# A change to a kernel

A Trainium2 kernel in Tile for eight cores. Each change is traced through the code before it is run; then its result is given, and at the end why.

## The inputs

From the reference program:

~~~python
kernel_name = 'mk_cond_resid_d1_seqx_r2_696c7f'
~~~

The reference program's inputs, by name, type and shape, before any split over the cores:

~~~text
x: bfloat16 [4, 1024, 512]
cond_256: bfloat16 [4, 128]
L0_cond_Wq: bfloat16 [512, 512]
L0_cond_Wk: bfloat16 [512, 512]
L0_cond_Wv: bfloat16 [512, 512]
L0_cond_Wo: bfloat16 [512, 512]
L0_cond_g1w: bfloat16 [512, 128]
L0_cond_g1b: bfloat16 [512]
L0_cond_b1w: bfloat16 [512, 128]
L0_cond_b1b: bfloat16 [512]
L0_cond_g2w: bfloat16 [512, 128]
L0_cond_g2b: bfloat16 [512]
L0_cond_b2w: bfloat16 [512, 128]
L0_cond_b2b: bfloat16 [512]
L0_cond_gate_w: bfloat16 [2048, 512]
L0_cond_hid_w: bfloat16 [2048, 512]
L0_cond_out_w: bfloat16 [512, 2048]
~~~

## The kernel

This version passes the check below.

~~~python
from contextlib import ExitStack
import concourse.bass as bass
from concourse import mybir
from concourse.libnrt import (
    PhysicalAddress,
    get_dma_mask_from_physical,
    logical_to_physical_core_id,
)
from concourse.masks import make_identity
from concourse.kernels.custom_comms.operand import DstId, remote_transfer
BF = mybir.dt.bfloat16
F32 = mybir.dt.float32
ALU = mybir.AluOpType
ACTF = mybir.ActivationFunctionType
ET = mybir.EngineType
P = 128
SC = 32.0 ** -0.5
EPS = 1e-6
REC_LO, REC_HI = 1e-18, 1e18
I32 = mybir.dt.int32
SLOTS = (0, 1, 4, 5, 2, 3, 6, 7)
def input_shard_spec():
    eight = ("core_a", "core_b", "hbm")
    return {
        "x": (("core_a", "core_b"), None, None),
        "cond_256": (("core_a", "core_b"), None),
        "L0_cond_Wq": ("hbm", None),
        "L0_cond_Wk": ("hbm", None),
        "L0_cond_Wv": ("hbm", None),
        "L0_cond_gate_w": (eight, None),
        "L0_cond_hid_w": (eight, None),
        "L0_cond_out_w": (None, eight),
    }
def phys(arm, rank):
    base = arm.logical - arm.logical % 8
    return logical_to_physical_core_id(base + rank, arm.node_id_4, trn_type="TRN2")
def route(arm, rank):
    dst = phys(arm, rank)
    return PhysicalAddress.from_phys(dst, node_id=arm.node_id_4), get_dma_mask_from_physical(arm.pa.phys, dst)
def kernel(tc, ins, outs):
    nc = tc.nc
    W = {k[len("L0_cond_"):]: v for k, v in ins.items() if k.startswith("L0_cond_")}
    x, cond = ins["x"], ins["cond_256"]
    orow = outs[0][:, :, :].rearrange("b (h q) d -> (b h) q d", h=2)
    with ExitStack() as stack:
        stack.enter_context(tc.manual_schedule(engines={ET.PE, ET.Activation, ET.DVE, ET.Pool}))
        cp = stack.enter_context(tc.sbuf_pool(name="const", bufs=1))
        wp = stack.enter_context(tc.sbuf_pool(name="work", bufs=2))
        fb = stack.enter_context(tc.sbuf_pool(name="fb", bufs=1))
        early_ctx = tc.sbuf_pool(name="early", bufs=1)
        ep = early_ctx.__enter__()
        pre_ctx = tc.psum_pool(name="pre", bufs=7)
        pp = pre_ctx.__enter__()
        every = cp.tile([P, 8, 3072], BF, name="every")
        PIECES = [(0, 2, 0, 512), (2, 1, 0, 512), (3, 1, 0, 256), (3, 1, 256, 512)]
        gats = {pc: cp.tile([P, 8, pc[1], pc[3] - pc[2]], BF, name=f"gat{i}") for i, pc in enumerate(PIECES)}
        ofull = [cp.tile([P, 2, 2, 256], BF, name=f"ofull{b}") for b in range(2)]
        mine = ep.tile([P, 3072], BF, name="mine")
        xs = ep.tile([P, 8, 512], BF, name="xs")
        gw = cp.tile([P, 4, 4, P], BF, name="gw")
        gb = cp.tile([P, 4, 4], BF, name="gb")
        tcol = cp.tile([P, 1], BF, name="tcol")
        wq = ep.tile([P, 2, 512], BF, name="wq")
        wk = ep.tile([P, 2, 512], BF, name="wk")
        wv = ep.tile([P, 2, 512], BF, name="wv")
        wg = ep.tile([P, 2, 512], BF, name="wg")
        wh = ep.tile([P, 2, 512], BF, name="wh")
        wd = ep.tile([P, 4, 256], BF, name="wd")
        wo = cp.tile([P, 4, 512], BF, name="wo")
        xo = cp.tile([P, 4, 512], BF, name="xo")
        ld = nc.sync.dma_start
        def xload(a):
            ld(out=xs[:, a:a + 2, :], in_=x[0, a * P:(a + 2) * P, :].rearrange("(t p) d -> p t d", p=P))
        def condload(i, n):
            ld(out=gw[:, i], in_=W[n + "w"].rearrange("(p c) t -> p c t", p=P))
            ld(out=gb[:, i], in_=W[n + "b"].rearrange("(p c) -> p c", p=P))
        def wload(t, n):
            ld(out=t[:], in_=W[n].rearrange("(a p) d -> p a d", p=P))
        xload(0)
        xload(4)
        ld(out=tcol[:], in_=cond[0, :].rearrange("(p o) -> p o", o=1))
        condload(0, "g1")
        condload(1, "b1")
        wload(wk, "Wk")
        wload(wq, "Wq")
        xload(2)
        xload(6)
        wload(wv, "Wv")
        wload(wg, "gate_w")
        wload(wh, "hid_w")
        wload(wd, "out_w")
        wload(wo, "Wo")
        condload(2, "g2")
        condload(3, "b2")
        pid = nc.sync.partition_id()
        own0 = nc.sync.snap((pid % 2) * 512)
        ld(out=xo[:], in_=x[0, bass.ds(own0, 512), :].rearrange("(t p) d -> p t d", p=P))
        ident = cp.tile([P, P], BF, name="ident")
        nhalf = cp.tile([P, 8], F32, name="nhalf")
        warm = cp.tile([P, 1], F32, name="warm")
        hot = cp.tile([P, 512], BF, name="hot")
        nc.vector.memset(hot[:], 0.0)
        vv = cp.tile([P, 8, 8, 33], BF, name="vv")
        nc.vector.memset(warm[:], 0.0)
        nc.scalar.activation(warm[:], warm[:], ACTF.Exp)
        nc.gpsimd.memset(nhalf[:], -0.5)
        make_identity(nc, ident[:])
        nc.gpsimd.memset(vv[:, :, :, 32:33], 1.0)
        ms = cp.tile([P, 8], F32, name="ms")
        rs = cp.tile([P, 8], F32, name="rs")
        xr = ep.tile([P, 8, 512], BF, name="xr")
        xnT = ep.tile([P, 4, 1024], BF, name="xnT")
        gbv = cp.tile([P, 4, 4], F32, name="gbv")
        gT = [cp.tile([P, 8, P], BF, name=f"gT{i}") for i in range(2)]
        wqT = ep.tile([P, 4, 256], BF, name="wqT")
        wkT = ep.tile([P, 4, 256], BF, name="wkT")
        wvT = ep.tile([P, 4, 256], BF, name="wvT")
        woT = cp.tile([P, 4, 512], BF, name="woT")
        qT = cp.tile([P, 2, 1024], BF, name="qT")
        kT = cp.tile([P, 2, 1024], BF, name="kT")
        def rms(ssq, rstd, n):
            v = wp.tile([P, 8], F32, name="rmsv")
            nc.vector.tensor_scalar(v[:, :n], ssq, 1.0 / 512, EPS, ALU.mult, ALU.add)
            nc.gpsimd.tensor_tensor(rstd, v[:, :n], nhalf[:, :n], ALU.pow)
        def sumsq(a):
            junk = wp.tile([P, 512], BF, name="junk")
            nc.scalar.activation(junk[:], xs[:, a], ACTF.Square, accum_out=ms[:, a:a + 1])
            junk = wp.tile([P, 512], BF, name="junkv")
            nc.vector.tensor_tensor_reduce(junk[:], xs[:, a + 1], xs[:, a + 1], 1.0, 0.0, ALU.mult, ALU.add, ms[:, a + 1:a + 2])
            rms(ms[:, a:a + 2], rs[:, a:a + 2], 2)
        def rescale(a):
            for t in (a, a + 1):
                nc.vector.tensor_scalar(xr[:, t], xs[:, t], rs[:, t:t + 1], None, ALU.mult)
        def copy(eng, dst, src):
            (nc.vector.tensor_copy if eng == "v" else nc.scalar.copy)(dst, src)
        def wtrans_group(pool, tag, dst, src, na, b0, per, eng, stride=False):
            pt = pool.tile([P, per, na * P], BF, name=tag)
            for b in range(per):
                for a in range(na):
                    s = src[:, a, b0 + b::4] if stride else src[:, a, (b0 + b) * P:(b0 + b + 1) * P]
                    nc.tensor.transpose(pt[:, b, a * P:(a + 1) * P], s, ident[:])
            copy(eng, dst[:, b0:b0 + per, :], pt[:])
        def cond_trans(pool, tag, i0, eng):
            pt = pool.tile([P, 8, P], BF, name=tag)
            for i in range(2):
                for c in range(4):
                    nc.tensor.transpose(pt[:, i * 4 + c], gw[:, i0 + i, c], ident[:])
            copy(eng, gT[i0 // 2][:], pt[:])
        def cond_mm(pool, tag, i0):
            pv = pool.tile([P, 8], F32, name=tag)
            for j in range(8):
                nc.tensor.matmul(pv[:, j:j + 1], gT[i0 // 2][:, j], tcol[:], start=j == 0, stop=True, skip_group_check=True)
            nc.vector.tensor_tensor(gbv[:, i0:i0 + 2].rearrange("p i c -> p (i c)"), pv[:],
                                    gb[:, i0:i0 + 2].rearrange("p i c -> p (i c)"), ALU.add)
        def affine(c, hb, src, eng):
            dst = xnT[:, c, hb * 512:(hb + 1) * 512]
            if eng == "a":
                nc.scalar.activation(dst, src, ACTF.Identity, bias=gbv[:, 1, c:c + 1], scale=gbv[:, 0, c:c + 1])
            else:
                nc.vector.tensor_scalar(dst, src, gbv[:, 0, c:c + 1], gbv[:, 1, c:c + 1], ALU.mult, ALU.add)
        def proj_mm(ps, w, quad, tb_, c):
            nc.tensor.matmul(ps[:], w[:, c, quad * P:(quad + 1) * P], xnT[:, c, tb_ * 512:(tb_ + 1) * 512], start=c == 0, stop=c == 3)
        def run(g):
            for _ in g:
                pass
        hpt = pp.tile([P, 512], F32, name="heat", bufs=1)
        def heat(n):
            for _ in range(n):
                nc.tensor.matmul(hpt[:], hot[:, 0:P], hot[:], start=True, stop=True)
        heat(10)
        sumsq(0)
        sumsq(4)
        rescale(0)
        rescale(4)
        pts = [pp.tile([P, 512], BF, name="pre") for c in range(4)]
        def xt(hs):
            for c in range(4):
                for s in (2 * hs, 2 * hs + 1):
                    nc.tensor.transpose(pts[c][:, s * P:(s + 1) * P], xr[:, SLOTS[s], c::4], ident[:])
        cond_trans(pp, "pre", 0, "a")
        xt(0)
        wtrans_group(pp, "pre", wkT, wk, 2, 0, 4, "a", True)
        xt(1)
        cond_mm(pp, "pre", 0)
        wtrans_group(pp, "pre", wqT, wq, 2, 0, 4, "a", True)
        for c in range(4):
            affine(c, 0, pts[c][:], "v")
        def sq_act(a):
            junk = wp.tile([P, 512], BF, name="junk")
            nc.scalar.activation(junk[:], xs[:, a], ACTF.Square, accum_out=ms[:, a:a + 1])
        def sq_dve(a):
            junk = wp.tile([P, 512], BF, name="junkv")
            nc.vector.tensor_tensor_reduce(junk[:], xs[:, a], xs[:, a], 1.0, 0.0, ALU.mult, ALU.add, ms[:, a:a + 1])
        sq_act(2)
        sq_act(6)
        sq_act(7)
        sq_dve(3)
        rms(ms[:, 2:4], rs[:, 2:4], 2)
        heat(2)
        psk = pp.tile([P, 512], F32, name="pre")
        for c in range(4):
            proj_mm(psk, wkT, 0, 0, c)
            if c < 3:
                heat(1)
        copy("v", kT[:, 0, 0:512], psk[:])
        psq = pp.tile([P, 512], F32, name="pre")
        for c in range(4):
            proj_mm(psq, wqT, 0, 0, c)
        copy("a", qT[:, 0, 0:512], psq[:])
        rms(ms[:, 6:8], rs[:, 6:8], 2)
        rescale(2)
        wtrans_group(pp, "pre", wvT, wv, 2, 0, 4, "v", True)
        rescale(6)
        heat(2)
        for gt in gats.values():
            nc.gpsimd.memzero(gt[:])
        pre_ctx.__exit__(None, None, None)
        pss = stack.enter_context(tc.psum_pool(name="ps_s", bufs=2, reuse_waits="tile"))
        psa = stack.enter_context(tc.psum_pool(name="ps_acc", bufs=2, reuse_waits="tile"))
        psm = stack.enter_context(tc.psum_pool(name="ps_mm", bufs=2, reuse_waits="tile"))
        cc = stack.enter_context(tc.collective(
            replica_groups=[list(range(8))],
            shared_outs=[every[:], ofull[0][:], ofull[1][:]] + [gt[:] for gt in gats.values()], sems=7))
        state = {}
        ob = [cp.tile([P, 4, 256], BF, name=f"ob{b}") for b in range(2)]
        recs = [cp.tile([P, 4, 8], F32, name=f"recs{b}") for b in range(2)]
        cnt = cp.tile([P, 2], BF, name="cnt")
        ones = cp.tile([P, 1], BF, name="ones")
        nc.gpsimd.memset(ones[:], 1.0)
        flag = cp.tile([1, 2], I32, name="flag")
        ms2 = cp.tile([P, 4], F32, name="ms2")
        rs2 = cp.tile([P, 4], F32, name="rs2")
        SEM = 0.2
        now = {"pe": 0.0, "act": 0.0, "dve": 0.0, "pool": 0.0}
        at = {}
        banks = [0.0, 0.0]
        nbank = [0]
        def op(eng, dur, ready=0.0):
            now[eng] = max(now[eng], ready) + dur
            return now[eng] + SEM
        def bank():
            return banks[nbank[0] % 2]
        def take(release):
            banks[nbank[0] % 2] = release
            nbank[0] += 1
        def proj(dst, w, quad, tb_, key):
            yield max(bank(), at["x", tb_]), 0.53
            ps = psm.tile([P, 512], F32, name="mm")
            for c in range(4):
                proj_mm(ps, w, quad, tb_, c)
                if c == 1:
                    op("pe", 0.53, max(bank(), at["x", tb_]))
                    yield now["pe"], 0.53
            nc.vector.tensor_copy(dst[:, quad, tb_ * 512:(tb_ + 1) * 512], ps[:])
            at[key, quad, tb_] = op("dve", 0.6, op("pe", 0.53))
            take(at[key, quad, tb_])
        def vproj(s):
            yield max(bank(), at["x", s // 4]), 0.53
            ps = psm.tile([P, 2, 256], F32, name="mm")
            for i in range(2):
                for c in range(4):
                    nc.tensor.matmul(ps[:, i], xnT[:, c, (s + i) * P:(s + i + 1) * P], wvT[:, c, :], start=c == 0, stop=c == 3)
                if i == 0:
                    op("pe", 0.53, max(bank(), at["x", s // 4]))
                    yield now["pe"], 0.53
            nc.vector.tensor_copy(vv[:, s:s + 2, :, 0:32], ps[:].rearrange("p s (h d) -> p s h d", h=8))
            at["v", s] = at["v", s + 1] = op("dve", 0.6, op("pe", 0.53))
            take(at["v", s])
        def wtrans(dst, src, na, b0, per, stride):
            yield bank(), 0.56
            wtrans_group(psm, "mm", dst, src, na, b0, per, "v", stride)
            take(op("dve", 0.6, op("pe", 0.56, bank())))
        def filler_a():
            for hc in range(2):
                yield max(bank(), at["xr"]), 0.56
                pt = psm.tile([P, 2, 512], BF, name="mm")
                for c in (2 * hc, 2 * hc + 1):
                    for s in range(4):
                        nc.tensor.transpose(pt[:, c % 2, s * P:(s + 1) * P], xr[:, SLOTS[4 + s], c::4], ident[:])
                e = op("pe", 0.56, max(bank(), at["xr"]))
                for c in (2 * hc, 2 * hc + 1):
                    affine(c, 1, pt[:, c % 2], "v")
                    at["x", 1] = op("dve", 0.45, e)
                take(at["x", 1])
            yield from vproj(0)
            yield from proj(kT, wkT, 0, 1, "k")
            yield from vproj(2)
            yield from vproj(4)
            yield from vproj(6)
            yield from proj(kT, wkT, 1, 0, "k")
            yield from proj(qT, wqT, 1, 0, "q")
            at["easy"] = 0.0
            yield from proj(kT, wkT, 1, 1, "k")
            mv = mine[:].rearrange("p (w k h) -> p w k h", w=3, k=4)
            yield from wtrans(mv[:, 0], wg, 2, 0, 4, True)
            yield from wtrans(mv[:, 1], wh, 2, 0, 4, True)
            yield from wtrans(mine[:, 2048:3072].rearrange("p (k h) -> p k h", k=2), wd, 4, 0, 2, False)
            state["inc"] = cc.remote_dma_broadcast_einops(every[:], mine[:], remote_sem=cc.sems[0], repeat="R p f -> S p R f")
            at["every"] = now["dve"] + 22.0
            for quad in range(2):
                yield from proj(qT, wqT, quad, 1, "q")
            at["early"] = 0.0
            at["late"] = 0.0
            for b0 in (0, 2):
                yield from wtrans(woT, wo, 4, b0, 2, False)
            yield bank(), 0.56
            cond_trans(psm, "mm", 2, "v")
            e = op("dve", 0.6, op("pe", 0.56, bank()))
            take(e)
            yield max(bank(), e), 0.1
            cond_mm(psm, "mm", 2)
            take(op("dve", 0.1, op("pe", 0.1, max(bank(), e))))
        class Source:
            def __init__(self):
                self.q = []
                self.head = None
            def add(self, g):
                self.q.append(g)
            def peek(self):
                while self.head is None and self.q:
                    self.head = next(self.q[0], None)
                    if self.head is None:
                        self.q.pop(0)
                return self.head
            def emit(self):
                self.peek()
                self.head = next(self.q[0], None)
                if self.head is None:
                    self.q.pop(0)
        fill, urgent, hcs = Source(), Source(), Source()
        pre = [Source(), Source()]
        outb = [Source(), Source()]
        units = [(b, 2 * q + i, m) for b in range(2) for q in range(2) for m in range(8) for i in range(2)]
        Sx, accs = {}, {}
        def emit_qk(u):
            b, p, m = u
            quad = p // 2
            S = pss.tile([P, 2, 512], F32, name="S")
            for i in range(2):
                h = 2 * p + i
                r = slice(32 * (h % 4), 32 * (h % 4) + 32)
                nc.tensor.matmul(S[:, i], kT[r, quad, m * P:(m + 1) * P], qT[r, quad, b * 512:(b + 1) * 512], start=True, stop=True)
            e = op("pe", 0.3, max(at["q", quad, b], at["k", quad, m // 4], at.get(("S", p % 2), 0.0)))
            pT = wp.tile([P, 2, 512], BF, name="pT", bufs=8)
            nc.scalar.activation(pT[:], S[:], ACTF.Exp, scale=SC)
            Sx[u] = pT
            at["S", p % 2] = at["exp", u] = op("act", 0.904, e)
        def emit_pv(u):
            b, p, m = u
            if m == 0:
                accs[p] = psa.tile([P, 512], F32, name="acc")[:, 0:264].rearrange("p (k d) -> p k d", k=8)
            acc, pT = accs[p], Sx.pop(u)
            for i in range(2):
                for t in range(4):
                    k = i * 4 + t
                    nc.tensor.matmul(acc[:, k], pT[:, i, t * P:(t + 1) * P], vv[:, m, 2 * p + i], start=(m == 0 and k == 0), stop=m == 7, skip_group_check=True)
            e = op("pe", 0.25, max(at["exp", u], at["v", m], at.get(("acc", p % 2), 0.0) if m == 0 else 0.0))
            if m == 7:
                rec = recs[b][:, p]
                nc.vector.reciprocal(rec, acc[:, :, 32])
                op("dve", 0.2, e)
                if p == 3:
                    guard_count(b)
                    at["cnt", b] = op("dve", 0.3)
                dst = ob[b][:, :, p * 64:(p + 1) * 64].rearrange("p t (i d) -> p i t d", i=2)
                nc.vector.tensor_tensor(
                    dst, acc[:, :, 0:32].rearrange("p (i t) d -> p i t d", i=2),
                    rec.rearrange("p (i t) -> p i t", i=2).unsqueeze(3).to_broadcast([P, 2, 4, 32]), ALU.mult)
                at["acc", p % 2] = op("dve", 0.45)
        qF = qT[:].rearrange("p a l -> p (a l)")
        kF = kT[:].rearrange("p a l -> p (a l)")
        vF = vv[:].rearrange("p m h d -> p (m h d)")
        oF = [o[:].rearrange("p t d -> p (t d)") for o in ob]
        GENG = mybir.ALL_ENGINES
        def guard_count(b):
            t = wp.tile([P, 32], F32, name="gt")
            r = recs[b][:].rearrange("p a k -> p (a k)")
            nc.vector.tensor_scalar(t[:], r, REC_LO, None, ALU.is_ge)
            nc.vector.scalar_tensor_tensor(t[:], r, REC_HI, t[:], ALU.is_le, ALU.mult, accum_out=cnt[:, b:b + 1])
        def guard_flag(b):
            ps = psm.tile([1, 1], F32, name="mm")
            nc.tensor.matmul(ps[:], cnt[:, b:b + 1], ones[:], start=True, stop=True)
            nc.vector.tensor_copy(flag[:, b:b + 1], ps[:])
        def guard(b):
            v = nc.values_load(flag[:, b:b + 1], engines=GENG, min_val=0, max_val=4096)
            with tc.If(v < 4096, preferred_fallthrough_block=False):
                with tc.For_i(0, 2) as quad:
                    with tc.For_i(0, 4) as t:
                        for j in range(4):
                            r = slice(32 * j, 32 * j + 32)
                            kz = fb.tile([P, 1024], BF, name="kz")
                            nc.vector.memset(kz[:], 0.0)
                            nc.vector.tensor_copy(kz[r, :], kF[r, bass.ds(quad * 1024, 1024)])
                            mx = fb.tile([P, 8], F32, name="fmx")
                            pT = fb.tile([P, 2, 512], BF, name="fp")
                            S = [psm.tile([P, 512], F32, name="mm") for _ in range(2)]
                            for i in range(2):
                                nc.tensor.matmul(S[i][:], qF[:, bass.ds(quad * 1024 + t * P + b * 512, P)],
                                                 kz[:, i * 512:(i + 1) * 512], start=True, stop=True)
                                nc.vector.reduce_max(mx[:, i:i + 1], S[i][:], axis=mybir.AxisListType.X)
                            nc.vector.tensor_tensor(mx[:, 2:3], mx[:, 0:1], mx[:, 1:2], ALU.max)
                            nc.vector.tensor_scalar(mx[:, 3:4], mx[:, 2:3], -SC, None, ALU.mult)
                            for i in range(2):
                                nc.scalar.activation(pT[:, i], S[i][:], ACTF.Exp, bias=mx[:, 3:4], scale=SC, accum_out=mx[:, 4 + i:5 + i])
                            nc.vector.tensor_tensor(mx[:, 6:7], mx[:, 4:5], mx[:, 5:6], ALU.add)
                            nc.vector.reciprocal(mx[:, 7:8], mx[:, 6:7])
                            pt = psm.tile([P, 8, P], BF, name="mm")
                            for m in range(8):
                                nc.tensor.transpose(pt[:, m], pT[:, m // 4, (m % 4) * P:(m % 4 + 1) * P], ident[:])
                            pn = fb.tile([P, 2, 512], BF, name="fn")
                            nc.vector.tensor_copy(pn[:].rearrange("p i q -> p (i q)"), pt[:].rearrange("p m q -> p (m q)"))
                            po = psm.tile([P, 32], F32, name="mm")
                            for m in range(8):
                                nc.tensor.matmul(po[:], pn[:, m // 4, (m % 4) * P:(m % 4 + 1) * P],
                                                 vF[:, bass.ds(quad * 132 + m * 264 + j * 33, 32)], start=m == 0, stop=m == 7)
                            nc.vector.tensor_scalar(oF[b][:, bass.ds(t * 256 + quad * P + j * 32, 32)], po[:], mx[:, 7:8], None, ALU.mult)
        def exchange(b):
            for arm in tc.SwitchCoreId([ET.Pool], n=256):
                s = arm.logical % 2
                tr = []
                for d in range(2):
                    pa, mask = route(arm, arm.logical % 8 - s + d)
                    tr.append(remote_transfer(
                        dst_ids=[DstId(rid=pa.rid, pnc=pa.pnc)], dma_engine_mask=mask & (0xFF00 if d else 0xFF),
                        remote_sem=cc.sems[1 + b].sem, src=ob[b][:, 2 * d:2 * d + 2, :], dst=ofull[b][:, s]))
                cc.remote_dma_fused(tr)
        late = {}
        def guarded(b):
            at["flag"] = 0.0
            yield max(bank(), at["cnt", b] + (0.0 if b else 0.8)), 0.1
            del at["flag"]
            guard_flag(b)
            e = op("dve", 0.1, op("pe", 0.1, max(bank(), at["cnt", b])))
            take(e)
            yield e, 1.5
            guard(b)
            for eng in ("pe", "act", "dve"):
                op(eng, 1.2, e)
            exchange(b)
            at["o", b] = now["pe"] + 3.0
            if b:
                pre[0].add(chain(1, (0,)))
            else:
                fill.add(chain(0, (0, 1)))
        def out_T(b):
            cc.wait_inc(cc.sems[1 + b], 16, acquire=[ofull[b][:]])
            yield max(bank(), at["o", b]), 0.56
            oT = late["oT", b] = late["lp"].tile([P, 4, 256], BF, name="oT")
            pt = psm.tile([P, 4, 256], BF, name="mm")
            for t in range(2):
                for c in range(4):
                    nc.tensor.transpose(pt[:, c, t * P:(t + 1) * P], ofull[b][:, c // 2, t, (c % 2) * P:(c % 2 + 1) * P], ident[:])
            e = op("pe", 0.56, max(bank(), at["o", b]))
            if b:
                nc.vector.tensor_copy(oT[:, :, 0:P], pt[:, :, 0:P])
                nc.scalar.copy(oT[:, :, P:256], pt[:, :, P:256])
                e = max(op("dve", 0.35, e), op("act", 0.45, e))
            else:
                nc.vector.tensor_copy(oT[:], pt[:])
                e = op("dve", 0.6, e)
            take(e)
            at["oT", b] = e
            late["x2T", b] = late["lp"].tile([P, 4, 256], BF, name="x2T")
            late["xr2", b] = late["lp"].tile([P, 2, 512], BF, name="xr2")
            late["h", b] = late["lp"].tile([P, 4096], BF, name="h")
        def chain(b, ts):
            lp, x1, xx = late["lp"], late["x1"], late["xx"]
            if ts[0] == 0:
                yield from out_T(b)
            oT, x2T, xr2 = late["oT", b], late["x2T", b], late["xr2", b]
            if b and ts == (0,):
                pre[1].add(chain(1, (1,)))
            for t in ts:
                g = 2 * b + t
                yield max(bank(), at["oT", b]), 1.28 if b else 1.07
                ps = psm.tile([P, 512], F32, name="mm")
                if b:
                    nc.tensor.matmul(ps[:], ident[:], xo[:, g], start=True, stop=False)
                for c in range(4):
                    nc.tensor.matmul(ps[:], oT[:, c, t * P:(t + 1) * P], woT[:, c, :], start=not b and c == 0, stop=c == 3)
                e = op("pe", 1.28 if b else 1.07, max(bank(), at["oT", b]))
                junk = lp.tile([P, 512], BF, name="junk2")
                if b:
                    nc.scalar.activation(junk[:], ps[:], ACTF.Square, accum_out=ms2[:, g:g + 1])
                    nc.vector.tensor_copy(x1[:, g], ps[:])
                    d = op("act", 0.75, e)
                    take(max(d, op("dve", 0.65, e)))
                else:
                    nc.vector.tensor_tensor(x1[:, g], ps[:], xo[:, g], ALU.add)
                    take(op("dve", 0.65, e))
                    nc.vector.tensor_tensor_reduce(junk[:], x1[:, g], x1[:, g], 1.0, 0.0, ALU.mult, ALU.add, ms2[:, g:g + 1])
                    d = op("dve", 0.6)
            g0, n = 2 * b + ts[0], len(ts)
            rms(ms2[:, g0:g0 + n], rs2[:, g0:g0 + n], n)
            d = op("pool", 0.67, op("dve", 0.1, d))
            for t in ts:
                g = 2 * b + t
                nc.vector.tensor_scalar(xr2[:, t], x1[:, g], rs2[:, g:g + 1], None, ALU.mult)
                e = op("dve", 0.4, d)
            if ts[-1] == 1:
                for t in range(2):
                    g = 2 * b + t
                    nc.gpsimd.tensor_tensor(xx[:, g], x1[:, g], xo[:, g], ALU.add)
            yield max(bank(), e), 0.28 * n
            pt = psm.tile([P, 4, n * P], BF, name="mm")
            for c in range(4):
                for t in ts:
                    nc.tensor.transpose(pt[:, c, (t - ts[0]) * P:(t - ts[0] + 1) * P], xr2[:, t, c::4], ident[:])
            e = op("pe", 0.28 * n, max(bank(), e))
            for c in range(4):
                dst = x2T[:, c, ts[0] * P:(ts[-1] + 1) * P]
                if b and c % 2:
                    nc.scalar.activation(dst, pt[:, c], ACTF.Identity, bias=gbv[:, 3, c:c + 1], scale=gbv[:, 2, c:c + 1])
                    d = op("act", 0.3, e)
                else:
                    nc.vector.tensor_scalar(dst, pt[:, c], gbv[:, 2, c:c + 1], gbv[:, 3, c:c + 1], ALU.mult, ALU.add)
                    d = op("dve", 0.16 + 0.08 * n, e)
            take(d)
            if b:
                at["x2", 1, ts[0]] = d
                hcs.add(hidden_b(ts[0]))
                return
            at["x2"] = d
            cc.wait_inc(cc.sems[0], state["inc"], acquire=[every[:]])
            yield from mlp_a()
        def swiglu(dst, gate, hid, n):
            lp = late["lp"]
            th = lp.tile([P, n], BF, name="th", bufs=3)
            nc.scalar.activation(th[:], gate, ACTF.Tanh, scale=0.5)
            t1 = lp.tile([P, n], F32, name="t1", bufs=3)
            nc.vector.scalar_tensor_tensor(t1[:], th[:], 1.0, gate, ALU.add, ALU.mult)
            nc.vector.scalar_tensor_tensor(dst, t1[:], 0.5, hid, ALU.mult, ALU.mult)
        def mlp_a():
            xx = late["xx"]
            lp, x2T = late["lp"], late["x2T", 0]
            h = late["h", 0]
            h0 = 0
            while h0 < 16:
                ready = max(at["x2"], at["every"], (0.0 if "attn" in at else bank()))
                if h0 >= HOLD and "attn" not in at:
                    at["held"] = 0.0
                yield ready, 1.07 * (2 if "attn" in at and h0 % 2 == 0 else 1)
                at.pop("held", None)
                wide = "attn" in at
                n = 2 if wide and h0 % 2 == 0 and not urgent.peek() else 1
                gh = (pss if wide else psm).tile([P, 2, n * 256], F32, name="S" if wide else "mm")
                for wi in range(2):
                    for q in range(n):
                        r, o = (h0 + q) // 2, ((h0 + q) % 2) * P
                        for k in range(4):
                            f = wi * 1024 + k * 256 + o
                            nc.tensor.matmul(gh[:, wi, q * 256:(q + 1) * 256], every[:, r, f:f + P], x2T[:, k], start=k == 0, stop=k == 3)
                e = op("pe", 1.07 * n, ready)
                if "attn" in at and "flag" in at:
                    urgent.emit()
                swiglu(h[:, h0 * 256:(h0 + n) * 256], gh[:, 0], gh[:, 1], n * 256)
                e = op("dve", 0.47 * n + 0.2, op("act", 0.27 * n, e))
                if not wide:
                    take(e)
                h0 += n
            hr = e
            res = gats[0, 2, 0, 512][:, 0]
            for t in range(2):
                ps = None
                for hq in range(0, 16, 4):
                    if "attn" not in at:
                        at["held"] = 0.0
                    rb = max(hr, abank())
                    yield rb, 1.07
                    at.pop("held", None)
                    if ps is None:
                        ps = psa.tile([P, 512], F32, name="acc")
                    for hc in range(hq, hq + 4):
                        r, o = hc // 2, 2048 + (hc % 2) * 512
                        nc.tensor.matmul(ps[:], h[:, hc * 256 + t * P:hc * 256 + (t + 1) * P], every[:, r, o:o + 512], start=hc == 0, stop=hc == 15)
                    e = op("pe", 1.07, rb)
                nc.vector.tensor_tensor(res[:, t], ps[:], xx[:, t], ALU.add)
                atake(op("dve", 0.6, e))
            send(0, 2, 0, 512, res, cc.sems[3])
        accb, naccb = [0.0, 0.0], [0]
        def abank():
            return accb[naccb[0] % 2]
        def atake(release):
            accb[naccb[0] % 2] = release
            naccb[0] += 1
        def hidden_b(t):
            lp, x2T = late["lp"], late["x2T", 1]
            hb = late["h", 1]
            groups = [(0, 4), (4, 4), (8, 4)] + ([(12, 2), (14, 2)] if t else [(12, 4)])
            for h0, n in groups:
                yield max(at["x2", 1, t], at["every"]), 0.53 * n
                gh = pss.tile([P, 2, 512], F32, name="S")
                for wi in range(2):
                    for q in range(n):
                        r, o = (h0 + q) // 2, ((h0 + q) % 2) * P
                        for k in range(4):
                            f = wi * 1024 + k * 256 + o
                            nc.tensor.matmul(gh[:, wi, q * P:(q + 1) * P], every[:, r, f:f + P], x2T[:, k, t * P:(t + 1) * P], start=k == 0, stop=k == 3)
                e = op("pe", 0.53 * n, max(at["x2", 1, t], at["every"]))
                a0 = t * 2048 + h0 * P
                swiglu(hb[:, a0:a0 + n * P], gh[:, 0, 0:n * P], gh[:, 1, 0:n * P], n * P)
                at["h", t, h0 // 4] = op("dve", 0.3 * n + 0.3, op("act", 0.14 * n, e))
            outb[t].add(out_b(t))
        def out_b(t):
            lp = late["lp"]
            hb, xx = late["h", 1], late["xx"]
            A, B = (0, 256), (256, 512)
            plan = [(A, 0), (A, 1), (A, 2), (B, 0), (A, 3), (B, 1), (B, 2), (B, 3)] if t else [((0, 512), q) for q in range(4)]
            acc = {}
            for (c0, c1), hq in plan:
                rb = max(at["h", t, hq], abank() if c0 not in acc else 0.0)
                dur = 0.0021 * (c1 - c0)
                yield rb, dur
                if c0 not in acc:
                    acc[c0] = psa.tile([P, 512], F32, name="acc")
                ps = acc[c0]
                for hc in range(4 * hq, 4 * hq + 4):
                    r, o = hc // 2, 2048 + (hc % 2) * 512
                    nc.tensor.matmul(ps[:, c0:c1], hb[:, t * 2048 + hc * P:t * 2048 + (hc + 1) * P], every[:, r, o + c0:o + c1], start=hc == 0, stop=hc == 15)
                e = op("pe", dur, rb)
                if hq == 3:
                    g = 2 + t
                    res = gats[g, 1, c0, c1][:, 0]
                    nc.vector.tensor_tensor(res[:, 0], ps[:, c0:c1], xx[:, g, c0:c1], ALU.add)
                    atake(op("dve", 0.6, e))
                    sem = cc.sems[4 + t + (c0 > 0)]
                    send(g, 1, c0, c1, res, sem)
                    recv(g, 1, c0, c1, sem)
        stores = []
        def store(dst, src):
            st = nc.sync.dma_start(out=dst, in_=src)
            for other in stores:
                tc.declare_no_dep(st.ins, other.ins, reason="output stores are disjoint")
            stores.append(st)
        def send(g, n, c0, c1, src, sem):
            for arm in tc.SwitchCoreId([ET.Pool], n=256):
                rank = arm.logical % 8
                if rank:
                    pa, mask = route(arm, 0)
                    cc.remote_dma(gats[g, n, c0, c1][:, rank], src, remote_sem=sem, pid=pa.pnc, routing_id=pa.rid, dma_engine_mask=mask)
        def recv(g, n, c0, c1, sem):
            for arm in tc.SwitchCoreId([ET.Pool], n=256):
                if arm.logical % 8 == 0:
                    tot = sum(bin(get_dma_mask_from_physical(phys(arm, r), arm.pa.phys)).count("1") for r in range(1, 8))
                    cc.wait_inc(sem, tot, acquire=[gats[g, n, c0, c1][:]])
            with tc.If(pid == 0):
                for t in range(n):
                    store(orow[:, (g + t) * P:(g + t + 1) * P, c0:c1].rearrange("r p d -> p r d"), gats[g, n, c0, c1][:, :, t])
        for quad, hb in ((0, 0),):
            at["k", quad, hb] = at["q", quad, hb] = 0.0
        at["x", 0] = 0.0
        at["xr"] = 0.7
        fill.add(filler_a())
        nq = npv = 0
        HOLD = 14
        EPSL, SLACK = 0.05, 0.6
        while npv < len(units):
            cand = []
            if urgent.peek():
                cand.append((urgent.peek()[0], 0, urgent.emit))
            starved = False
            if nq < len(units):
                b, p, m = units[nq]
                kq, kk = ("q", p // 2, b), ("k", p // 2, m // 4)
                if kq not in at or kk not in at:
                    starved = True
                elif nq - npv < 6:
                    cand.append((max(at[kq], at[kk], at.get(("S", p % 2), 0.0)), 1, "qk"))
            if npv < nq:
                u = units[npv]
                if ("v", u[2]) not in at:
                    starved = True
                else:
                    cand.append((max(at["exp", u], at["v", u[2]], at.get(("acc", u[1] % 2), 0.0) if u[2] == 0 else 0.0), 2, "pv"))
            qk_ready = [c[0] for c in cand if c[1] == 1]
            if fill.peek() and "held" not in at:
                r, dur = fill.peek()
                free = starved or not qk_ready or ("mlp0" in at) or max(now["pe"], r) + dur <= qk_ready[0] + SLACK
                if free:
                    cand.append((r, 0.5 if starved else 3, fill.emit))
            ready = [c for c in cand if c[0] <= now["pe"] + EPSL]
            pick = min(ready, key=lambda c: c[1]) if ready else min(cand, key=lambda c: c[0])
            if pick[2] == "qk":
                u = units[nq]
                if u == (1, 0, 0):
                    while "early" not in at:
                        fill.emit()
                    early_ctx.__exit__(None, None, None)
                    late["lp"] = lp = stack.enter_context(tc.sbuf_pool(name="late", bufs=2, reuse_waits="tile"))
                    late["x1"] = lp.tile([P, 4, 512], F32, name="x1", bufs=1)
                    late["xx"] = lp.tile([P, 4, 512], F32, name="xx", bufs=1)
                emit_qk(u)
                nq += 1
            elif pick[2] == "pv":
                u = units[npv]
                emit_pv(u)
                npv += 1
                if u[1:] == (3, 7):
                    urgent.add(guarded(u[0]))
                    if u[0] == 0:
                        at["mlp0"] = 0.0
            else:
                pick[2]()
        at["attn"] = 0.0
        late_recv = False
        sources = [urgent, pre[0], pre[1], fill, outb[0], hcs, outb[1]]
        while any(x.peek() for x in sources):
            cand = [(x.peek()[0], i, x) for i, x in enumerate(sources) if x.peek()]
            ready = [c for c in cand if c[0] <= now["pe"] + EPSL]
            pick = min(ready, key=lambda c: c[1]) if ready else min(cand, key=lambda c: c[0])
            pick[2].emit()
            if not late_recv and not fill.peek() and ("x2", 1, 1) in at:
                recv(0, 2, 0, 512, cc.sems[3])
                late_recv = True
~~~

## The check

Each version is built for the chip and then run in the instruction-level simulator with its race detector on. The run must end, and the outputs must be finite and agree with the reference within bounds. A version can fail by a data race, a semaphore race, a deadlock, NaN or inf, wrong values, a read of memory that it has not written, or a refusal by the build. The simulator fills memory that was never written with NaN and refuses most reads of bytes that still belong to an earlier tile. Tile gives a tile its slot at its first write; tiles of one tag take their slots in the order in which the code first writes them, while other ready work may be reordered; a deadlock over slots is found when the kernel is built. The race detector takes semaphore waits and drains, with what follows from them, as order. Queue order serves between TensorE's matmuls and transposes, except in the row-tile case below; on another engine it does not order a compute instruction's write after an earlier compute instruction's read, whatever the distance. It also counts as data races, when nothing orders them, two engines on one PSUM bank and 32-partition quadrant, reads included; two matmuls from different row tiles of one tiling mode into one bank and quadrant; and two Pool instructions in which different Q7 cores both read or both write the same 16 partitions, the cores being counted from each operand's start partition. A wait on an engine's compute instruction covers its earlier compute instructions. Most reads of SBUF or PSUM bytes last written under another tensor's name are refused, padding included.

## Change 1, to the kernel above

~~~diff
--- before.py
+++ after.py
@@ -297,10 +297,10 @@
             yield from wtrans(mine[:, 2048:3072].rearrange("p (k h) -> p k h", k=2), wd, 4, 0, 2, False)
             state["inc"] = cc.remote_dma_broadcast_einops(every[:], mine[:], remote_sem=cc.sems[0], repeat="R p f -> S p R f")
             at["every"] = now["dve"] + 22.0
-            for quad in range(2):
-                yield from proj(qT, wqT, quad, 1, "q")
+            yield from proj(qT, wqT, 0, 1, "q")
+            at["late"] = 0.0
+            yield from proj(qT, wqT, 1, 1, "q")
             at["early"] = 0.0
-            at["late"] = 0.0
             for b0 in (0, 2):
                 yield from wtrans(woT, wo, 4, b0, 2, False)
             yield bank(), 0.56
@@ -438,10 +438,14 @@
                 op(eng, 1.2, e)
             exchange(b)
             at["o", b] = now["pe"] + 3.0
-            if b:
-                pre[0].add(chain(1, (0,)))
-            else:
-                fill.add(chain(0, (0, 1)))
+            if not b:
+                while "early" not in at:
+                    fill.emit()
+                early_ctx.__exit__(None, None, None)
+                late["lp"] = lp = stack.enter_context(tc.sbuf_pool(name="late", bufs=2, reuse_waits="tile"))
+                late["x1"] = lp.tile([P, 4, 512], F32, name="x1", bufs=1)
+                late["xx"] = lp.tile([P, 4, 512], F32, name="xx", bufs=1)
+            pre[0].add(chain(b, (0,) if b else (0, 1)))
         def out_T(b):
             cc.wait_inc(cc.sems[1 + b], 16, acquire=[ofull[b][:]])
             yield max(bank(), at["o", b]), 0.56
@@ -522,7 +526,7 @@
                 return
             at["x2"] = d
             cc.wait_inc(cc.sems[0], state["inc"], acquire=[every[:]])
-            yield from mlp_a()
+            fill.add(mlp_a())
         def swiglu(dst, gate, hid, n):
             lp = late["lp"]
             th = lp.tile([P, n], BF, name="th", bufs=3)
@@ -654,10 +658,12 @@
         nq = npv = 0
         HOLD = 14
         EPSL, SLACK = 0.05, 0.6
+        RATE_A, RATE_B, credit = 0.4, 0.6, 0.0
         while npv < len(units):
             cand = []
-            if urgent.peek():
-                cand.append((urgent.peek()[0], 0, urgent.emit))
+            for x in (urgent, pre[0]):
+                if x.peek():
+                    cand.append((x.peek()[0], 0, x.emit))
             starved = False
             if nq < len(units):
                 b, p, m = units[nq]
@@ -675,26 +681,24 @@
             qk_ready = [c[0] for c in cand if c[1] == 1]
             if fill.peek() and "held" not in at:
                 r, dur = fill.peek()
-                free = starved or not qk_ready or ("mlp0" in at) or max(now["pe"], r) + dur <= qk_ready[0] + SLACK
+                late_by = max(now["pe"], r) + dur - min(qk_ready, default=1e9)
+                free = starved or late_by <= 0 or (credit > 0 and late_by <= SLACK and not ("late" in at and "x2" not in at))
                 if free:
-                    cand.append((r, 0.5 if starved else 3, fill.emit))
+                    cand.append((r, 0.5 if starved else 3 if late_by <= 0 else 0.7, "fill"))
             ready = [c for c in cand if c[0] <= now["pe"] + EPSL]
             pick = min(ready, key=lambda c: c[1]) if ready else min(cand, key=lambda c: c[0])
-            if pick[2] == "qk":
+            if pick[2] == "fill":
+                credit -= fill.peek()[1]
+                fill.emit()
+            elif pick[2] == "qk":
                 u = units[nq]
-                if u == (1, 0, 0):
-                    while "early" not in at:
-                        fill.emit()
-                    early_ctx.__exit__(None, None, None)
-                    late["lp"] = lp = stack.enter_context(tc.sbuf_pool(name="late", bufs=2, reuse_waits="tile"))
-                    late["x1"] = lp.tile([P, 4, 512], F32, name="x1", bufs=1)
-                    late["xx"] = lp.tile([P, 4, 512], F32, name="xx", bufs=1)
                 emit_qk(u)
                 nq += 1
             elif pick[2] == "pv":
                 u = units[npv]
                 emit_pv(u)
                 npv += 1
+                credit += RATE_B if "x2" in at else RATE_A
                 if u[1:] == (3, 7):
                     urgent.add(guarded(u[0]))
                     if u[0] == 0:
~~~

### Trace

1. The diff, in order.
   - Hunk 1 (`filler_a`): `at["late"]` now lies between the second-half Q projections for quad 0 and quad 1. `at["early"]` follows both. Touches psm tag "mm", `qT`, and the pool `early`.
   - Hunk 2 (`guarded`): for b=0, after `guard(0)` and `exchange(0)`, runs `while "early" not in at: fill.emit()`, closes `early`, opens `late` and allocates `x1` and `xx`. Both chains go to `pre[0]`.
   - Hunk 3 (`chain`): `mlp_a` becomes an item of `fill`.
   - Hunks 4 and 5 (first loop): `pre[0]` joins at priority 0; a credit governs `fill`; after "late" and before "x2" fill runs only if starved or if it fits before the next QK. The drain of `early` before unit (1,0,0) is gone.

2. Names and lifetimes. `late["lp"]` is read by `chain`, `out_T`, `swiglu`, `mlp_a`, `hidden_b` and `out_b`. All start after `pre[0].add(chain(b, ...))`, which follows the allocation. Readers of `early` tiles (`xnT`, `wqT`, `mine`, `xr`) all come before `at["early"]` in `filler_a`; `wo` and `gw` belong to `cp`. That ordering is sound.

3. What did the removed block provide? QK of unit 32, (1,0,0), is issued before PV of unit 31, (0,3,7), whenever QK leads. The old block emitted fill until "early", so both Q projections were complete. Only `wtrans`, `cond_trans` and `cond_mm` remained, and each allocates and evacuates its psm tile between yields. `proj` does not: `ps = psm.tile(...)`, two matmuls, then `yield now["pe"], 0.53`, then two matmuls and the `tensor_copy`. It holds one of the two "mm" slots across a yield.
   Question: can `guarded(0)` now run while `proj(qT, wqT, 1, 1, "q")` stands at that yield? The scheduler is deterministic Python, so it can be followed by hand.

4. First trips. QK 0 and 1 end at PE 0.6. Fill, starved on V, emits the two transposes (to 1.82) with x half 1 ready at 3.46. QK 2 and 3 follow, then `vproj(0)` to 3.868. QK 4 and 5 end at 4.628 with six units ahead, so QK is barred and half of k(0,1) goes in. Credit is negative, so fill moves on starvation or a gap.

5. Middle. Unit 16 is starved until k(1,0) and q(1,0) are issued at 17.74. QK 16 and 17 end at 19.34, and half of k(1,1) fits the gap, to 19.87. The steady period is then 0.904: QK 0.3, PV 0.25, gap 0.354, too small for 0.53. Unit 24 starves on k(1,1), which finishes at 25.698. Credit after 24 PVs is 24*0.4 - 9.6, about 0. The three `mine` transposes end at 28.086, 30.544 and 31.654. The first half of q(0,1) ends at 33.28.

6. Unit 31's QK ends at 33.58. Unit 32 lacks ("q",0,1), so fill is starved and finishes it: PE 34.11, q ready at 35.11. "late" is now set, so credit no longer helps.
   - PV 29 and 30 outrank gap fill (2 against 3) and end at 34.61. Then 34.61+0.53 exceeds 35.11, so fill is refused.
   - PV 31 starts at 35.066 and ends at 35.316. `urgent.add(guarded(0))` runs; count ready is about 36.26, so its yield is 37.06.
   - QK 32 ends at 35.616 and QK 33 at 35.916. QK 34 and PV 32 are ready at 36.920.
   - Fill fits: 35.916+0.53 = 36.446. The first half of q(1,1) is emitted and its "mm" tile acquired.
   - The second half would end at 36.976, after 36.920, so it is refused.
   - QK 34 ends at 37.220. `urgent` is ready at priority 0, so `guard_flag(0)` is emitted, to 37.320, with its next yield at about 37.820.
   - PV 32 ends at 37.570; 37.570+0.53 exceeds QK 35's 37.82, so fill is refused again. `urgent` is next, and `guard(0)` is emitted.

7. How fragile is that? The gap after QK 33 is 0.2+0.904+0.2-0.3 = 1.004. One half of 0.53 fits; two take 1.06. The refusals after it do not turn on rounding either: PV 32 outranks a gap fill, and if QK 35 came first, `urgent` would still win at priority 0. Starvation cannot rescue the projection, because ("q",1,1) is first needed by unit 48 and the lead is at most six. The estimate is therefore fairly firm.

8. Slots at `guard(0)`. Pool `ps_mm` has `bufs=2`, tag "mm". Slot A holds the q(1,1) accumulator, with matmuls c=2, c=3 and the copy to `qT` not yet written in the program. Slot B held the flag tile and is freed by `nc.vector.tensor_copy(flag[:, b:b + 1], ps[:])`.
   `guard` writes `S = [psm.tile([P, 512], F32, name="mm") for _ in range(2)]`. Both S tiles stay live until the two Exp activations. If S[0] takes B, S[1] needs A; with rotation S[0] already needs A.

9. Can A be released first? Its release follows the `tensor_copy` in `proj`, which follows matmuls c=2 and c=3. These come only from the `while "early" not in at: fill.emit()` placed after `guard(b)` and `exchange(b)`. `manual_schedule` names PE, Activation, DVE and Pool, and the guard sits in a `tc.If` block that outside instructions cannot enter. So PE would need S[1]'s matmul to pass before the matmuls whose copy frees A. The two wait on each other.
   The branch being untaken at run time does not help: its slots must be assigned when the kernel is built. Where that cycle is found, the build stops.

10. Remaining places. By the time `chain(0)` enters `pre[0]`, the drain has finished both projections, so its mm tiles meet no half-open `proj`. `mlp_a` on `fill` comes behind the rest of `filler_a`, which writes `woT` and `gbv`. But `chain(0)` at priority 0 can be emitted before those writes: `at["early"]` is set before the `wtrans(woT, ...)` calls and before `cond_mm(psm, "mm", 2)`, while the chain reads `woT[:, c, :]` and `gbv[:, 2, c:c + 1]`. Between "late" and "x2" fill has only gaps, so this is a possible read of unwritten bytes. It depends on more of the schedule and lies later than step 9.

11. Weighing. The traced schedule reaches a cycle over the two "mm" slots inside `guard(0)`, a build-time stop before any simulated read. The possible early read of `woT` or `gbv` ranks second. The forecast is a deadlock over PSUM slots.

Verdict before the run: it deadlocks (chance of passing: 6 in 100).

### Result

The version deadlocked.

~~~text
concourse.bass_interp.DeadlockException: Deadlock detected!
Tile mm_976 (needed by I-946, BassTileConditionalBlock from kernel.py::386) is waiting for a slot of tag 'mm' (without tag= or offset=, a tile's tag is its name) of pool 'ps_mm' (bufs=2); only 1 of that tag's slots is held (by mm_912), but this control-flow block can't start until as many are free as its body uses.
If the tiles on a line above must be live at the same time, raise bufs= for their tag or give some of them another tag.
Core 0, ins I-1123, BassTileSwitchBlock from kernel.py::418 deadlocked waiting for instruction I-1122, InstTensorScalarPtr from kernel.py::416 to complete in instruction I-1123
Core 0, ins I-1123, BassTileSwitchBlock from kernel.py::418 deadlocked waiting for instruction I-1008, InstTensorScalarPtr from kernel.py::416 to complete in instruction I-1123
Core 0, ins I-1123, BassTileSwitchBlock from kernel.py::418 deadlocked waiting for instruction I-946, BassTileConditionalBlock from kernel.py::386 to start in instruction I-1123
Core 0, ins I-1380, InstMatmult from kernel.py::162 deadlocked waiting for instruction I-946, BassTileConditionalBlock from kernel.py::386 to start in instruction I-1380
Core 0, ins I-1381, InstMatmult from kernel.py::162 deadlocked waiting for instruction I-1380, InstMatmult from kernel.py::162 to start in instruction I-1381
Core 0, ins I-1382, InstTensorCopy from kernel.py::254 deadlocked waiting for instruction I-1381, InstMatmult from kernel.py::162 to complete in instruction I-1382
Core 0, ins I-1382, InstTensorCopy from kernel.py::254 deadlocked waiting for instruction I-946, BassTileConditionalBlock from kernel.py::386 to start in instruction I-1382
Core 0, ins I-1383, BassTilePoolBoundary (release
~~~

## Trying a fix

Steps 8 and 9 found it: mm_912 is the held q(1,1) accumulator, mm_976 a tile of block I-946, guard(0). Filler_a must drain before guard(0); draining all of it also mends step 10's early chain(0) reads of woT and gbv.

~~~diff
--- before.py
+++ after.py
@@ -434,4 +434,7 @@
             take(e)
             yield e, 1.5
+            if not b:
+                while fill.peek():
+                    fill.emit()
             guard(b)
             for eng in ("pe", "act", "dve"):
@@ -440,6 +443,4 @@
             at["o", b] = now["pe"] + 3.0
             if not b:
-                while "early" not in at:
-                    fill.emit()
                 early_ctx.__exit__(None, None, None)
                 late["lp"] = lp = stack.enter_context(tc.sbuf_pool(name="late", bufs=2, reuse_waits="tile"))
~~~

At guard(0) fill holds only filler_a, since mlp_a joins after "x2", so the loop ends with both "mm" slots free to be released, and with woT and gbv written before chain(0) is queued. Later psm users write and evacuate their tile between yields, so guard(1) meets no open one. The remaining risk is the new order of chain(0) and mlp_a among the second half's units, which the deadlock hid; no further cycle or early read shows in the code. Chance of passing: 83 in 100.

The patched version passed the check.

The run confirms that draining `filler_a` before `guard(0)` cures the deadlock; the patched version was not run on a chip. It adds more order than the cycle needs, which is one half of `proj(qT, wqT, 1, 1, "q")`. The `woT` and `gbv` work could follow `exchange(0)`, ahead of `chain(0)`; the patch gives up its placing in gaps. No run tested the early reads of step 10 alone.

## Why change 1 failed

The deciding rule comes from the message: a control-flow block "can't start until as many are free as its body uses", so one free "mm" slot does not let the block begin. In the passing kernel the drain `while "early" not in at: fill.emit()` stood before QK of unit (1,0,0), so both second-half Q projections were finished before `guard(0)`.

On a chip. The build stops while the instructions are being ordered, so no program exists and nothing reaches a chip.

The trace in hindsight. The forecast was right, by the right cause. Step 6 decided it: one half of q(1,1) fits, 35.916+0.53 = 36.446, and the second is refused, 36.976 against 36.920. Steps 4 and 7 hold, as do the order of picks and the refusals in step 6 and the credit in step 5, 24*0.4 - 9.6 = 0; the other times of step 5 were not recounted one by one.

Steps 8 and 9 inferred the block's behaviour before the run; the result settles it, with a block-wide demand for free slots. The doubt of step 10, `woT` or `gbv` read before its write, stays open for the failing version, which stopped at the build. The patched version does not have it, since all of `filler_a` is emitted before `chain(0)` is queued.

To carry over. When a change moves a drain of generators past the emission of a conditional block, check whether any generator is suspended while holding a slot of a tag the block's body uses, and compare the free slots with what the body needs.
